# A change to a kernel

A Trainium2 kernel in raw Bass. Each change is traced through the code before it is run; then its result is given, and at the end why.

## The inputs

From the reference program:

~~~python
kernel_name = 'mk_adj_preln_d2_adj_128_8f1b4a'
~~~

The reference program's inputs, by name, type and shape:

~~~text
x: float32 [16, 1024, 128]
adj: float32 [1024, 1024]
L0_gnn_weight: float32 [128, 128]
L0_gnn_bias: float32 [128]
L1_gnn_w3_w: float32 [128, 256]
L1_gnn_w3_b: float32 [128]
L1_gnn_u3_w: float32 [128, 128]
L1_gnn_u3_b: float32 [128]
L1_gnn_w4_w: float32 [128, 256]
L1_gnn_w4_b: float32 [128]
L1_gnn_w5_w: float32 [128, 256]
L1_gnn_w5_b: float32 [128]
L1_gnn_u5_w: float32 [128, 128]
L1_gnn_u5_b: float32 [128]
~~~

## The kernel

This version passes the check below. Parts that the changes do not touch are left out, as marked.

~~~python
import concourse.bass as bass
from concourse import mybir
from contextlib import ExitStack
def gnn_kernel(nc, x, adj, w0, b0, w3, b3, u3, c3, w4, b4, w5, b5, u5, c5, out):
    F32 = mybir.dt.float32
    F16 = mybir.dt.float16
    I32 = mybir.dt.int32
    ACT = mybir.ActivationFunctionType
    ALU = mybir.AluOpType
    BATCHES, NODES, D = x.shape
    P = 128
    BLOCKS = NODES // P
    HALF = NODES // 2
    HB = BLOCKS // 2
    GROUPS = BATCHES // 4
    STEPS = 5
    END = STEPS - 1
    ROUNDS = 2 + 2 * STEPS
    EPS = 1e-5
    K_A0, K_S1, K_S2, K_A1, K_S3, K_B1, K_S4 = range(7)
    KS = 7
    STEP_ORDER = (K_A0, K_S1, K_S2, K_A1, K_S3, K_B1, K_S4)
    LAYER_ORDER = (K_A0, K_S1, K_S2, K_S3, K_A1, K_B1, K_S4)
    FIRST_ORDER = (K_A0, K_A1, K_S1, K_S2, K_S3, K_B1, K_S4)
    K_Y12 = KS
    DIRECT = ((0, K_A0, K_A1), (2, K_A0, K_A1), (3, K_Y12, K_S4), (1, K_Y12, K_S4))
    DIRECT_RANK = {0: 0, 2: 1, 3: 2, 1: 3}
    PLACE = {K_A0: 0, K_A1: 1, K_B1: 3, K_S2: 4, K_S4: 5, K_S3: 6, K_S1: 7}
    QUARTERS = (0, 3, 2, 1)
    POS = {0: 0, 3: 1, 2: 2, 1: 3}
    SIDES = (slice(0, 4, 3), slice(1, 3))
    SCALE16 = 1024.0
    TOP_EXP = 12
    M_SCALE = 2.0 ** -21
    M_EXP = 10 - 21
    EXP_UNIT = float(1 << 23)
    LEAST_EXP = 37.0
    NEWTON_STEPS = 3
    MOMENT_OPS = 6 + 4 * NEWTON_STEPS
    OPENING_OPS = 5 + 3 * NEWTON_STEPS
    RSQRT_GUESS = float(0x5F3759DF)
# ... lines 42 to 45 left out
    with ctx:
        def sb(name, shape, dt=F32):
            return ctx.enter_context(nc.sbuf_tensor(name, shape, dt))
        def two(name, shape, dt=F32):
            return [sb(f"{name}_{s}", shape, dt) for s in range(2)]
        def bank(name):
            return ctx.enter_context(nc.psum_tensor(name, [P, HALF], F32))
        def sem(name):
            return ctx.enter_context(nc.semaphore(name))
# ... lines 55 to 74 left out
        GATES, CAND = range(2)
# ... lines 76 to 81 left out
        BZ, BR, BV = range(3)
# ... lines 83 to 97 left out
        END_PLACE = ((0, 1, 2, 3), (0, 4, 2, 7))
        END_PARTS = ((slice(0, 2), slice(2, 4)), (slice(0, 8, 4), slice(2, 8, 5)))
# ... lines 100 to 120 left out
        ps_a, ps_b, ps_c = bank("ps_a"), bank("ps_b"), bank("ps_c")
        ps_u = [bank(f"ps_u{k}") for k in range(3)]
        ps_v = [bank(f"ps_v{k}") for k in range(2)]
        U_BANK = {0: ps_u[0], 3: ps_u[1], 2: ps_u[2], 1: ps_u[0]}
        V_BANK = {0: ps_v[0], 3: ps_v[1], 2: ps_v[0], 1: ps_v[1]}
        L_BANK = {0: ps_v[0], 3: ps_v[1], 2: ps_u[0], 1: ps_u[1]}
        END_BANK = {0: ps_u[0], 3: ps_u[1], 2: ps_u[2], 1: ps_a}
        ps_adj = ps_u + ps_v
        P_BANK = {K_A0: ps_a, K_S1: ps_c, K_S2: ps_a, K_A1: ps_b, K_S3: ps_a, K_B1: ps_a, K_S4: ps_c}
        OPENS = (K_A0, K_S1, K_A1)
        def direct_bank(g, q):
            return (ps_a, ps_b, ps_c)[(DIRECT_RANK[q] + g) % 3]
        w0_in = sem("w0_in")
        weights_in = sem("weights_in")
# ... lines 135 to 160 left out
        first_in = [[sem(f"first_in{s}{k}") for k in range(2)] for s in range(2)]
        prod_done = sem("prod_done")
        r_done = sem("r_done")
        z_done = sem("z_done")
# ... lines 165 to 174 left out
        evac_done = sem("evac_done")
# ... lines 176 to 187 left out
        m_lo_done = sem("m_lo_done")
# ... lines 189 to 206 left out
        def quarter(t, q):
            return t[:, HB * q:HB * (q + 1), :]
        def flat(t):
            return t.rearrange("p b d -> p (b d)")
        def rows(t, b0_, k0):
            return t[:, b0_:b0_ + HB, :].rearrange("p b (q k) -> p b q k", k=BLOCKS)[:, :, :, k0:k0 + HB]
        A11, A12 = rows(adj_in, 0, 0), rows(adj_in, 0, HB)
        A21, A22 = rows(adj_in, HB, 0), rows(adj_in, HB, HB)
        T_ROWS = {K_A0: A11, K_A1: A12, K_Y12: A21, K_S4: A22, K_S1: A11, K_S2: t2_rows, K_S3: A21, K_B1: A12}
        T_ORDER = (K_A0, K_A1, K_Y12, K_S4, K_S1, K_S2, K_S3, K_B1)
        def t_block(half, k):
            return y12[half] if k == K_Y12 else (t_hi, t_lo)[half][:, k, :, :]
        T_RANK = {k: n for n, k in enumerate(T_ORDER)}
        T_SUMMED = {K_S1: 1, K_S2: 2, K_S3: 3, K_B1: 4}
        def all_rounds(layer, step):
            layer(0, 0)
            layer(0, 1)
            for p in range(GROUPS):
                for t in range(END):
                    step(p, t, 0)
                    step(p, t, 1)
                if p + 1 < GROUPS:
                    layer(p + 1, 0)
                step(p, END, 0)
                if p + 1 < GROUPS:
                    layer(p + 1, 1)
                step(p, END, 1)
        def final(p):
            return p == GROUPS - 1
        def layer_before(p, t, slot):
            if slot == 0 and t == 0 and p == 0:
                return 0, 1
            if t == END and not final(p):
                return p + 1, slot
            return None
        def n_step(p, t, slot):
            return 2 * STEPS * p + 2 * t + slot
        def n_sum(p, t, slot):
            return 2 * END * p + 2 * t + slot
        def n_layer(p, slot):
            return 2 * p + slot
        def in_ny(p, slot):
            return slot == (0 if p > 0 else 1)
        def g_step(p, t, slot):
            return ROUNDS * p + 2 + 2 * t + slot + (slot + 1 if t == END and not final(p) else 0)
        def g_layer(p, slot):
            return slot if p == 0 else ROUNDS * (p - 1) + 10 + 2 * slot
        def made(g, k, order=STEP_ORDER):
            return KS * g + order.index(k) + 1
        def made_direct(g, q):
            return KS * (g + 1) if DIRECT_RANK[q] == 3 else KS * g + DIRECT_RANK[q] + 1
        def step_of(s):
            p, rest = divmod(s, 2 * STEPS)
            return p, rest // 2, rest % 2
        def order_of(p, t, slot):
            return FIRST_ORDER if p == 0 and t == 0 and slot == 0 else STEP_ORDER
        def sums_made(s):
            p, t, slot = step_of(s)
            return n_sum(p, t, slot) + 1 if t < END else 2 * END * (p + 1)
        def steps_ahead(p, t, slot, dt, to_slot):
            return t == dt and slot == to_slot and not final(p)
        def moments(e, p, layer, slot):
            n, op = n_layer(p, slot), moment_op[layer]
            c = MOMENT_OPS * n
            st, v, t, r, g = stats[slot], var_eps[slot], newton[slot], rstd[slot], gap[slot]
            def wait_apart(done):
                e.wait_ge(op, c + done)
                e.sem_inc(moment_asked, 1)
            e.wait_ge(stats_done[layer], n + 1)
            e.tensor_tensor(mean[slot][:, :], st[:, :, 1], st[:, :, 4], op=ALU.add)
            e.tensor_tensor(g[:, :], st[:, :, 1], st[:, :, 4], op=ALU.subtract)
            e.tensor_tensor(v[:, :], st[:, :, 2], st[:, :, 5], op=ALU.add).then_inc(op, 1)
            e.wait_ge(op, c + 1)
            e.tensor_tensor(g[:, :], g[:, :], g[:, :], op=ALU.mult)
# ... lines 281 to 331 left out
        def n_place_free(e, p, layer, slot, part):
            ks = ((K_A0, K_A1), (K_B1,), (K_S1, K_S2), (K_S3, K_S4))[part]
            if layer == 0 and slot == 1 and p > 0:
                e.wait_ge(prod_done, max(made(g_layer(p, 0), k, LAYER_ORDER) for k in ks))
            elif layer == 0 and p > 1:
                e.wait_ge(prod_done, KS * (g_step(p - 1, 0, 0) + 1))
                e.wait_ge(out_ready, 4 * (p - 1))
            elif layer == 0 and p > 0:
                e.wait_ge(prod_done, KS * (g_step(0, 0, 1) + 1))
                for k in range(2):
                    e.wait_ge(first_in[1][k], 4 * 16)
            elif layer == 1 and slot == 0 and p > 0:
                e.wait_ge(prod_done, max(made(g_layer(p, 1), k, LAYER_ORDER) for k in ks))
            elif layer == 1 and slot == 1 and p > 0:
                e.wait_ge(prod_done, max(made(g_step(p - 1, END, 1), k) for k in ks))
            elif layer == 1 and slot == 1:
                e.wait_ge(prod_done, KS * (g_layer(0, 1) + 1))
        block = ctx.enter_context(nc.Block())
        @block.sync
        def _(sp):
            def batches(p, slot):
                return slice(4 * p + 2 * slot, 4 * p + 2 * slot + 2)
            def load_x(p, slot):
                n = n_layer(p, slot)
                if n == 3:
                    sp.wait_ge(t_lo_done, (KS + 1) * HB)
                if n >= 4:
                    sp.wait_ge(stored[n % 4], 16 * (n // 4))
                sp.dma_start(xr[n % 4].rearrange("p (n b) d -> p n (b d)", n=2),
                             x_dram[:, batches(p, slot), :]).then_inc(x_loaded[n % 4], 16)
            def store(p, slot):
                n = n_layer(p, slot)
                sp.wait_ge(out_ready, 2 * n + 2)
                sp.dma_start(out_dram[:, batches(p, slot), :],
                             xr[n % 4].rearrange("p (n b) d -> p n (b d)", n=2)
                             ).then_inc(stored[n % 4], 16)
            def turn(p, t, slot, g):
                s, e = n_step(p, t, slot), n_sum(p, t, slot)
                if t == 0 and slot == 0:
                    for k in range(2):
                        sp.wait_ge(first_in[1][k], 4 * 16 * (p + 1))
                for k, hi_done, hi, lo_done, lo in (
                        (K_A0, (h16_hi_done, 2 * s + 1), h16_hi[slot][:, 0, :],
                         (h16_lo_done, 2 * s + 1), h16_lo[slot][:, 0, :]),
                        (K_S1, (s16_hi_done, 2 * e + 1), s16_hi[:, 0, :], (s16_lo_done, 2 * e + 1), s16_lo[:, 0, :]),
                        (K_S2, (s16_hi_done, 2 * e + 1), s16_hi[:, 1, :], (s16_lo_done, 2 * e + 1), s16_lo[:, 1, :]),
                        (K_A1, (h16_hi_done, 2 * s + 2), h16_hi[slot][:, 1, :],
                         (h16_lo_done, 2 * s + 2), h16_lo[slot][:, 1, :]),
                        (K_S3, (s16_hi_done, 2 * e + 2), s16_hi[:, 2, :], (s16_lo_done, 2 * e + 2), s16_lo[:, 2, :]),
                        (K_B1, (h16_hi_done, 2 * s + 1), h16_hi[slot][:, 3, :],
                         (h16_lo_done, 2 * s + 1), h16_lo[slot][:, 3, :]),
                        (K_S4, (s16_hi_done, 2 * e + 2), s16_hi[:, 3, :], (s16_lo_done, 2 * e + 2), s16_lo[:, 3, :])):
                    sp.wait_ge(prod_done, made(g, k))
                    sp.wait_ge(*hi_done)
                    sp.dma_start_transpose(nx_hi[:, PLACE[k], :, :], hi).then_inc(turned_hi[k], 16)
                    sp.wait_ge(*lo_done)
                    sp.dma_start_transpose(nx_lo[:, PLACE[k], :, :], lo).then_inc(turned_lo[k], 16)
            def turn_end(p, slot):
                s = n_step(p, END, slot)
                if slot == 0:
                    for k in (K_S1, K_S2, K_S3, K_S4):
                        sp.wait_ge(turned_hi[k], 16 * 2 * END * (p + 1))
                        sp.wait_ge(turned_lo[k], 16 * 2 * END * (p + 1))
                else:
                    for k in range(2):
                        sp.wait_ge(first_in[0][k], 4 * 16 * (p + 2))
                for q in QUARTERS:
                    done, place = 2 * s + 1 + POS[q] // 2, END_PLACE[slot][q]
                    if slot == 1 and q != 2:
                        sp.wait_ge(prod_done, made(g_step(p + 1, 0, 0), {0: K_A0, 3: K_S1, 1: K_S2}[q]))
                    sp.wait_ge(h16_hi_done, done)
                    sp.dma_start_transpose(n16_hi[slot][:, place, :, :], h16_hi[slot][:, q, :]
                                           ).then_inc(last_hi_in[q] if final(p) else end_hi_in[q // 2], 16)
                    sp.wait_ge(h16_lo_done, done)
                    sp.dma_start_transpose(n16_lo[slot][:, place, :, :], h16_lo[slot][:, q, :]
                                           ).then_inc(last_lo_in[q] if final(p) else end_lo_in[q // 2], 16)
            def turn_first(p, slot):
                n = n_layer(p, slot)
                if p > 0:
                    for k in range(2):
                        sp.wait_ge(end_hi_in[k], 2 * 16 * (n - 1))
                        sp.wait_ge(end_lo_in[k], 2 * 16 * (n - 1))
                for q in range(4):
                    for done, source, dest in ((n_hi_done[1], ny_hi if in_ny(p, slot) else nx_hi, h16_hi[slot]),
                                               (n_lo_done[1], ny_lo if in_ny(p, slot) else nx_lo, h16_lo[slot])):
                        sp.wait_ge(done, 4 * n + 1 + q // 2)
                        sp.dma_start_transpose(dest[:, q, :].rearrange("p (b n) -> p b n", b=HB),
                                               flat(source[:, q, :, :])).then_inc(first_in[slot][q // 2], 16)
            load_x(0, 0)
            for b in range(BLOCKS):
                sp.dma_start(adj_in[:, b, :], adj_dram[b, :, :]).then_inc(adj_in_done[b], 16)
            load_x(0, 1)
            def layer(p, slot):
                if p == 0 and slot == 1:
                    turn_first(0, 0)
                elif slot == 1:
                    turn_end(p - 1, 0)
            def step(p, t, slot):
                g = g_step(p, t, slot)
                if t == 0 and slot == 0 and p > 0:
                    store(p - 1, 0)
                    turn_end(p - 1, 1)
                if t == 0 and slot == 1:
                    turn_first(p, 1)
                if steps_ahead(p, t, slot, 1, 0):
                    load_x(p + 1, 0)
                if t == 2 and slot == 1 and p > 0:
                    store(p - 1, 1)
                if steps_ahead(p, t, slot, 2, 1):
                    load_x(p + 1, 1)
                if t == END and slot == 1:
                    if final(p):
                        turn_end(p, 0)
                    else:
                        turn_first(p + 1, 0)
                elif t == END:
                    turn(p, t - 1, 1, g)
                elif slot == 1:
                    turn(p, t, 0, g)
                elif t > 0:
                    turn(p, t - 1, 1, g)
            all_rounds(layer, step)
            n = n_layer(GROUPS - 1, 0)
            for k, batch in enumerate((1, 0)):
                sp.wait_ge(out_ready, 2 * n + 1 + k)
                sp.dma_start(out_dram[:, BATCHES - 4 + batch, :], xr[n % 4][:, BLOCKS * batch:BLOCKS * (batch + 1), :
                                                                            ].rearrange("p b d -> p (b d)")
                             ).then_inc(stored[n % 4], 16)
            n = n_layer(GROUPS - 1, 1)
            for q in QUARTERS:
                sp.wait_ge(out_ready, 2 * n + 1 + POS[q])
                sp.dma_start(out_dram[:, BATCHES - 2 + q // 2, (q % 2) * HB * D:(q % 2 + 1) * HB * D],
                             flat(quarter(xr[n % 4], q))).then_inc(stored[n % 4], 16)
            for k in range(4):
                sp.wait_ge(stored[k], 16 * (GROUPS // 2 + {n % 4: 3, (n - 1) % 4: 1}.get(k, 0)))
        @block.gpsimd
        def _(pool):
# ... lines 469 to 499 left out
            def bias_x(p, slot):
                n = n_layer(p, slot)
                pool.wait_ge(b0_in, 16)
                pool.wait_ge(y_ready[0], 4 * n + 4)
                pool.dma_start(xr[n % 4], b0_rows[:, :].unsqueeze(1).to_broadcast([P, 2 * BLOCKS, D]),
                               accum_op=ALU.add).then_inc(x_biased[slot], 16)
            def normalise_late(slot):
                n = n_layer(0, slot)
                pool.wait_ge(moment_op[1], MOMENT_OPS * (n + 1))
                pool.wait_ge(n_lo_done[slot], 8 - 4 * slot)
                for b in range(2 * HB, 4 * HB):
                    last = nc.gpsimd.tensor_scalar(ysc[:, b, :], xr[n][:, b, :], rstd[slot][:, b:b + 1],
                                                   shift[slot][:, b:b + 1], ALU.mult, ALU.add)
                last.then_inc(y_late_op, 1)
                pool.wait_ge(y_late_op, slot + 1)
                nc.gpsimd.tensor_scalar(ysc[:, 2 * HB:4 * HB, :], ysc[:, 2 * HB:4 * HB, :], 0.0, None, ALU.max
                                        ).then_inc(y_late_done, 1)
# ... lines 517 to 533 left out
        def _(pe):
# ... lines 535 to 549 left out
            def transpose_weights():
                pe.wait_ge(w_scaled, 1)
                pe.wait_ge(t_lo_done, HB * (T_RANK[K_S1] + 1))
                pe.wait_ge(m_lo_done, 3)
                for k in range(1, 6):
                    last = nc.tensor.transpose((ps_v[1], ps_c)[k // 5][:, (k - 1) % 4 * D:((k - 1) % 4 + 1) * D],
                                               w_raw[:, k, :], ident[:, :])
                last.then_inc(wT_done, 1)
            def block_product(k, a_hi, a_lo, js=range(HB)):
                opens, o = k in OPENS, P_BANK[k]
                for j in js:
                    for n, (a, b) in enumerate(((a_hi, t_hi), (a_hi, t_lo), (a_lo, t_hi))):
                        last = nc.tensor.matmul(o[:, :], a[:, PLACE[k], j, :], b[:, k, j, :],
                                                start=(opens and j == 0 and n == 0), stop=(j == HB - 1 and n == 2),
                                                skip_group_check=not opens)
                if js[-1] == HB - 1:
                    last.then_inc(prod_done, 1)
            def bank_free(g, k):
                if g == 2 and k in (K_A0, K_A1):
                    pe.wait_ge(m_lo_done, 4 * g - (1 if k == K_A0 else 0))
                elif k == K_A0 and g > 0:
                    pe.wait_ge(m_lo_done, 4 * (g - 1) + 1 + POS[2])
                elif k == K_S1 and g > 0:
                    pe.wait_ge(c_done, 3 * g)
                elif k == K_S2:
                    pe.wait_ge(evac_done, 3 * g + 1)
                elif k == K_S3:
                    pe.wait_ge(evac_done, 3 * g + 2)
                elif k == K_B1:
                    pe.wait_ge(evac_done, 3 * g + 3)
                elif k == K_S4:
                    pe.wait_ge(c_done, 3 * g + 2)
            def direct_product(g, q):
                o = direct_bank(g, q)
                if g == 0 and DIRECT_RANK[q] == 3:
                    pe.wait_ge(m_lo_done, 1)
                elif g == 1:
                    pe.wait_ge(m_lo_done, DIRECT_RANK[q] + 2)
                batch = q // 2
                for half, k in enumerate(DIRECT[DIRECT_RANK[q]][1:]):
                    pe.wait_ge(t_hi_done, HB * (T_RANK[k] + 1))
# ... lines 591 to 593 left out
                    for j in range(HB):
                        for n, (a, b) in enumerate(((ny_hi, 0), (ny_hi, 1), (ny_lo, 0))):
                            last = nc.tensor.matmul(o[:, :], a[:, 4 * g + q - q % 2 + half, j, :],
                                                    t_block(b, k)[:, j, :], start=(half == 0 and j == 0 and n == 0),
                                                    stop=(half == 1 and j == HB - 1 and n == 2))
                last.then_inc(prod_done, KS - 3 if DIRECT_RANK[q] == 3 else 1)
            def split_count(n, k):
                return 4 * n + {K_A0: 1, K_A1: 1, K_B1: 2, K_S1: 3, K_S2: 3, K_S3: 4, K_S4: 4}[k]
            def layer_product(p, slot, k, js=range(HB)):
                n = n_layer(p, slot)
                if js[0] == 0:
                    bank_free(g_layer(p, slot), k)
                    pe.wait_ge(n_hi_done[0], split_count(n, k))
                    pe.wait_ge(n_lo_done[0], split_count(n, k))
                block_product(k, ny_hi, ny_lo, js)
            def rest_of_layer(p, slot):
                layer_product(p, slot, K_S1)
                layer_product(p, slot, K_S2)
                layer_product(p, slot, K_A1, range(HB // 2))
                layer_product(p, slot, K_S3)
                layer_product(p, slot, K_A1, range(HB // 2, HB))
                layer_product(p, slot, K_B1)
                layer_product(p, slot, K_S4)
            def step_product(p, t, slot, k):
                bank_free(g_step(p, t, slot), k)
                if p == 0 and t == 0 and slot == 0:
                    pe.wait_ge(t_hi_done, HB * (T_RANK[k] + 1))
# ... lines 621 to 633 left out
            def product(bank_out, w, a_hi, a_lo, q, start=True, stop=True, reopen=False):
                nc.tensor.matmul(bank_out[:, :], w_hi[:, w, :], a_hi[:, q, :], start=start, stop=False,
                                 skip_group_check=reopen)
                nc.tensor.matmul(bank_out[:, :], w_hi[:, w, :], a_lo[:, q, :], start=False, stop=False,
                                 skip_group_check=reopen)
                return nc.tensor.matmul(bank_out[:, :], w_lo[:, w, :], a_hi[:, q, :], start=False, stop=stop,
                                        skip_group_check=reopen)
            def u_product(slot, q):
                product(U_BANK[q], UZR, h16_hi[slot], h16_lo[slot], q, stop=False)
            def r_product(g, q):
                pe.wait_ge(m_hi_done, 4 * g + POS[q] + 1)
                pe.wait_ge(m_lo_done, 4 * g + POS[q] + 1)
                product(U_BANK[q], WR, m_hi, m_lo, q, start=False).then_inc(r_done, 1)
            def z_product(s, q):
                pe.wait_ge(r_ready, 4 * s + POS[q] + 1)
                product(U_BANK[q], WZR, m_hi, m_lo, q, start=False, reopen=True).then_inc(z_done, 1)
            def v_product(s, q):
                if 4 * s + POS[q] >= 2:
                    pe.wait_ge(cand_ready, 4 * s + POS[q] - 1)
                product(V_BANK[q], WV, m_hi, m_lo, q, stop=False)
                pe.wait_ge(rh_hi_done, 4 * s + POS[q] + 1)
                pe.wait_ge(rh_lo_done, 4 * s + POS[q] + 1)
                product(V_BANK[q], UV, rh_hi, rh_lo, q, start=False).then_inc(v_done, 1)
            def layer_out(p, slot, q):
                g, n = g_layer(p, slot), n_layer(p, slot)
                pe.wait_ge(m_hi_done, 4 * g + (DIRECT_RANK if p == 0 else POS)[q] + 1)
                pe.wait_ge(m_lo_done, 4 * g + (DIRECT_RANK if p == 0 else POS)[q] + 1)
                for k in range(HB):
                    c = slice(k * P, (k + 1) * P)
                    out_block = L_BANK[q][:, k * D:(k + 1) * D]
                    nc.tensor.matmul(out_block, m_hi[:, q, c], w_hi[:, L0, :], start=True, stop=False)
                    nc.tensor.matmul(out_block, m_hi[:, q, c], w_lo[:, L0, :], start=False, stop=False)
                    last = nc.tensor.matmul(out_block, m_lo[:, q, c], w_hi[:, L0, :], start=False, stop=True)
                last.then_inc(l0_done, 1)
            def layer(p, slot):
                if p == 0 and slot == 0:
                    transpose_rows(K_A0)
                    transpose_rows(K_A1, range(1))
                    pe.wait_ge(top_op, 4)
                    nc.tensor.matmul(ps_c[:, 0:2 * P], ones[:, :], top_diag[:, :, :].rearrange("p k n -> p (k n)"),
                                     start=True, stop=True).then_inc(top_spread, 1)
                    transpose_rows(K_A1, range(1, HB))
                    direct_product(0, 0)
                    transpose_rows(K_Y12)
# ... lines 678 to 680 left out
                    direct_product(0, 3)
                    transpose_rows(K_S1)
                    direct_product(0, 1)
                    transpose_rows(K_S2)
                    transpose_weights()
                elif p == 0:
                    direct_product(1, 0)
                    pe.wait_ge(w_hi_done, 2)
                    pe.wait_ge(w_lo_done, 2)
                    pe.wait_ge(t_hi_done, HB * (T_RANK[K_S2] + 1))
                    pe.wait_ge(t_lo_done, HB * (T_RANK[K_S2] + 1))
                    for q in QUARTERS:
                        layer_out(0, 0, q)
# ... lines 694 to 703 left out
                else:
                    s = n_step(p - 1, END, 0) if slot == 1 else n_step(p - 1, END - 1, 1)
                    layer_product(p, slot, K_A0)
                    v_product(s, 2)
                    v_product(s, 1)
                    rest_of_layer(p, slot)
            def step(p, t, slot):
                g, s, before = g_step(p, t, slot), n_step(p, t, slot), layer_before(p, t, slot)
                step_product(p, t, slot, K_A0)
                if before is None:
                    v_product(s - 1, 2)
                    v_product(s - 1, 1)
                else:
# ... lines 717 to 719 left out
                    for q in QUARTERS[3:] if p == 0 and t == 0 else QUARTERS:
                        layer_out(*before, q)
                if order_of(p, t, slot) == FIRST_ORDER:
                    step_product(p, t, slot, K_A1)
                    step_product(p, t, slot, K_S1)
                    step_product(p, t, slot, K_S2)
                else:
                    step_product(p, t, slot, K_S1)
                    step_product(p, t, slot, K_S2)
                    step_product(p, t, slot, K_A1)
                step_product(p, t, slot, K_S3)
                if t == 0:
# ... lines 732 to 762 left out
            def turn_kept(q):
                pe.wait_ge(kept_done, POS[q] + 1)
                for k in range(HB):
                    c = slice(k * P, (k + 1) * P)
                    nc.tensor.matmul(END_BANK[q][:, c], h[1][:, q, c], minus_ident, start=(k == 0), stop=True,
                                     skip_group_check=(k > 0))
            def turn_moved(q):
                pe.wait_ge(moved_done, POS[q] + 1)
                for k in range(HB):
                    c = slice(k * P, (k + 1) * P)
                    last = nc.tensor.matmul(END_BANK[q][:, c], cand[:, q, c], ident[:, :], start=False,
                                            stop=True, skip_group_check=True)
                last.then_inc(end_done, 1)
            def turn_state(q):
                pe.wait_ge(last_h_done, POS[q] + 1)
                for k in range(HB):
                    c = slice(k * P, (k + 1) * P)
                    last = nc.tensor.transpose(END_BANK[q][:, c], cand[:, q, c], ident[:, :])
                last.then_inc(end_done, 1)
# ... lines 782 to 788 left out
        def _(act):
# ... lines 790 to 800 left out
            def round_rows(k, js=range(HB)):
                for j in js:
                    unit = HB * T_RANK[k] + j
                    act.wait_ge(adjT_done, unit + 1)
                    nc.scalar.activation(t_block(0, k)[:, :, j * P:(j + 1) * P],
                                         ps_adj[unit % len(ps_adj)][:, :].rearrange("p (i q) -> p i q", q=P),
                                         ACT.Identity, scale=top_scale[:, 0:1]).then_inc(t_hi_done, 1)
            def round_weights():
                act.wait_ge(w0_in, 16)
                nc.scalar.activation(w_hi[:, L0, :], w_raw[:, L0, :], ACT.Identity, scale=top_scale[:, 1:2]
                                     ).then_inc(w_hi_done, 1)
            def round_turned_weights():
                act.wait_ge(wT_done, 1)
                nc.scalar.activation(w_hi[:, 1:5, :].rearrange("p k d -> p (k d)"), ps_v[1][:, :], ACT.Copy)
                nc.scalar.activation(w_hi[:, 5, :], ps_c[:, 0:D], ACT.Copy).then_inc(w_hi_done, 1)
            def ysc_free(p, layer, slot):
                if layer == 0 and slot == 0 and p > 0:
                    act.wait_ge(n_lo_done[1], 4 * n_layer(p - 1, 1) + 4)
                elif layer == 0 and slot == 1:
                    act.wait_ge(n_lo_done[0], 4 * n_layer(p, 0) + 4)
                elif layer == 1 and slot == 0:
                    act.wait_ge(n_lo_done[0], 4 * n_layer(p, 1) + 4)
                elif layer == 1 and slot == 1:
                    act.wait_ge(n_lo_done[1], 4 * n_layer(p, 0) + 4)
            def normalise(p, layer, slot, quarters=range(4)):
                n = n_layer(p, slot)
                act.wait_ge(moment_op[layer], MOMENT_OPS * (n + 1))
                if quarters[0] == 0:
                    ysc_free(p, layer, slot)
                source = xr[n % 4]
                for q in quarters:
                    for b in range(HB * q, HB * (q + 1)):
                        last = nc.scalar.activation(ysc[:, b, :], source[:, b, :], ACT.Relu,
                                                    bias=shift[slot][:, b:b + 1], scale=rstd[slot][:, b:b + 1])
                    last.then_inc(y_ready[layer], 3 if p == 0 and layer == 1 and q == 1 else 1)
            def round_n(p, layer, slot, part):
                n, dest = n_layer(p, slot), nx_hi if layer == 1 and not in_ny(p, slot) else ny_hi
                rows4 = ysc[:, :, :].rearrange("p (q b) d -> p q (b d)", q=4)
                dest8 = dest[:, :, :, :].rearrange("p k b d -> p k (b d)")
                if part < 2:
                    act.wait_ge(y_ready[layer], 4 * n + 2 * part + 2)
                else:
                    act.wait_ge(n_sum_done[layer], 4 * n + part + 1)
                if p == 0 and layer == 1 and part == 1:
                    act.wait_ge(y_late_done, slot + 1)
                n_place_free(act, p, layer, slot, part)
                at = ((slice(0, 2), slice(0, 2)), (slice(3, 4), slice(3, 4)) if layer == 0 else
                      (slice(2, 4), slice(2, 4)), (slice(0, 4, 3), slice(4, 8, 3)), (slice(1, 3), slice(5, 7)))[part]
                if layer == 0 and p == 0:
                    at = (slice(2 * part, 2 * part + 2), slice(4 * slot + 2 * part, 4 * slot + 2 * part + 2))
                nc.scalar.activation(dest8[:, at[1], :], rows4[:, at[0], :], ACT.Copy
                                     ).then_inc(n_hi_done[layer], 2 if layer == 0 and p == 0 else 1)
            def round_h(s, slot, side):
                act.wait_ge(h_ready, 2 * s + side + 1)
                nc.scalar.activation(h16_hi[slot][:, SIDES[side], :], h[slot][:, SIDES[side], :], ACT.Copy
                                     ).then_inc(h16_hi_done, 1)
            def round_s(p, t, slot, part):
                e = n_sum(p, t, slot)
                act.wait_ge(s_done, 4 * e + 2 * part + 2)
                for k in ((K_S1, K_S2), (K_S3, K_S4))[part]:
                    if e > 0:
                        act.wait_ge(turned_hi[k], 16 * e)
                if p > 0 and t == 0 and slot == 0:
                    act.wait_ge(out_ready, 4 * p - 2)
                nc.scalar.activation(s16_hi[:, 2 * part:2 * part + 2, :], state_sum[:, 2 * part:2 * part + 2, :],
                                     ACT.Copy).then_inc(s16_hi_done, 1)
            def evacuate(g, s, n, order=STEP_ORDER):
                k, q = ((K_A0, 0), (K_S2, 1), (K_S3, 3))[n]
                act.wait_ge(prod_done, made(g, k, order))
                if s > 0:
                    act.wait_ge(h_ready, 2 * (s - 1) + 1 + POS[q] // 2)
                if g > 2:
                    act.wait_ge(m_lo_done, 4 * (g - 1) + POS[q] + 1)
                nc.scalar.activation(m_sum[:, q, :], ps_a[:, :], ACT.Copy).then_inc(evac_done, 1)
            def round_m(g, q, order=STEP_ORDER):
                if g < 2:
                    if g == 1:
                        act.wait_ge(l0_done, POS[q] + 1)
                    act.wait_ge(prod_done, made_direct(g, q))
                    source = direct_bank(g, q)[:, :]
                elif q == 2:
                    act.wait_ge(prod_done, made(g, K_B1, order))
                    source = ps_a[:, :]
                else:
# ... lines 885 to 887 left out
            def candidate(s, q):
                act.wait_ge(v_done, 4 * s + POS[q] + 1)
                nc.scalar.activation(cand[:, q, :], V_BANK[q][:, :], ACT.Tanh,
                                     bias=bias[:, BV:BV + 1], scale=w_inv[:, CAND:CAND + 1]).then_inc(cand_ready, 1)
            def sigmoid_r(s, q):
                act.wait_ge(r_done, 4 * s + POS[q] + 1)
                nc.scalar.activation(rh[:, q, :], U_BANK[q][:, :], ACT.Sigmoid, bias=bias[:, BR:BR + 1],
                                     scale=w_inv[:, GATES:GATES + 1]).then_inc(r_ready, 1)
            def sigmoid_z(s, q):
                act.wait_ge(z_done, 4 * s + POS[q] + 1)
                if q == 0 and s > 0:
                    act.wait_ge(zdiff_done, 2 * s)
                    act.wait_ge(s16_lo_done, 2 * sums_made(s - 1))
                nc.scalar.activation(z[:, q, :], U_BANK[q][:, :], ACT.Sigmoid, bias=bias[:, BZ:BZ + 1],
                                     scale=w_inv[:, GATES:GATES + 1]).then_inc(z_ready, 1)
            def round_rh(s, q):
                act.wait_ge(rh_done, 4 * s + POS[q] + 1)
                nc.scalar.activation(rh_hi[:, q, :], rh[:, q, :], ACT.Copy).then_inc(rh_hi_done, 1)
            def layer(p, slot):
                g = g_layer(p, slot)
                if p == 0 and slot == 0:
                    normalise(0, 0, 0)
                    act.wait_ge(top_ready, 1)
                    round_rows(K_A0)
                    round_n(0, 0, 0, 0)
                    round_rows(K_A1)
                    round_n(0, 0, 0, 1)
                    round_rows(K_Y12)
# ... lines 916 to 920 left out
                    round_n(0, 0, 1, 0)
                    round_rows(K_S1)
                    normalise(0, 0, 1, range(2, 4))
                    round_m(g, 3)
                    round_n(0, 0, 1, 1)
                    round_m(g, 1)
                    round_rows(K_S2)
                    round_turned_weights()
                    act.wait_ge(bias_done, 1)
                elif p == 0:
                    round_m(g, 0)
                    round_m(g, 2)
# ... lines 933 to 940 left out
                else:
# ... lines 942 to 947 left out
                    candidate(s, 1)
                    evacuate(g, s + 1, 0, LAYER_ORDER)
                    round_h(s, other, 0)
                    evacuate(g, s + 1, 1, LAYER_ORDER)
                    round_h(s, other, 1)
                    if slot == 0:
                        normalise(p, 0, 1, range(1))
                    evacuate(g, s + 1, 2, LAYER_ORDER)
                    round_m(g, 0, LAYER_ORDER)
                    round_m(g, 3, LAYER_ORDER)
# ... lines 958 to 967 left out
            def step(p, t, slot):
                g, s, before = g_step(p, t, slot), n_step(p, t, slot), layer_before(p, t, slot)
                first0, first1 = t == 0 and slot == 0, t == 0 and slot == 1
                if before is None:
                    before_t = t if slot == 1 else (t - 1) % STEPS
                    before_p = p if s % (2 * STEPS) > 0 else p - 1
                    sums = before_t < END
                    candidate(s - 1, 3)
                    if steps_ahead(p, t, slot, 2, 1):
                        normalise(p + 1, 0, 0, range(1))
                    if steps_ahead(p, t, slot, 3, 0):
                        normalise(p + 1, 0, 0, range(2, 3))
                    if first0:
                        normalise(p, 1, 1, range(2))
                    if first1:
                        round_n(p, 1, 1, 3)
                    candidate(s - 1, 2)
                    candidate(s - 1, 1)
                    evacuate(g, s, 0)
                    round_h(s - 1, 1 - slot, 0)
                    if steps_ahead(p, t, slot, 2, 1):
                        normalise(p + 1, 0, 0, range(1, 2))
                    if steps_ahead(p, t, slot, 3, 0):
                        normalise(p + 1, 0, 0, range(3, 4))
                    if first0:
                        normalise(p, 1, 1, range(2, 3))
                    round_h(s - 1, 1 - slot, 1)
                    evacuate(g, s, 1)
                    if sums:
                        round_s(before_p, before_t, 1 - slot, 0)
                        round_s(before_p, before_t, 1 - slot, 1)
                    if first0:
                        round_n(p, 1, 1, 0)
                        normalise(p, 1, 1, range(3, 4))
                        round_n(p, 1, 1, 1)
                else:
                    if t == 0:
                        round_n(p, 1, 0, 3)
                    if t == END and slot == 0:
                        normalise(p + 1, 0, 1, range(2, 4))
                    if t == END and slot == 1:
                        round_n(p + 1, 1, 0, 0)
                        normalise(p + 1, 1, 0, range(2, 4))
                    evacuate(g, s, 0, order_of(p, t, slot))
                    if t == END and slot == 0:
                        round_n(p + 1, 0, 1, 0)
                        round_n(p + 1, 0, 1, 1)
                    if t == END and slot == 1:
                        round_n(p + 1, 1, 0, 1)
                    evacuate(g, s, 1, order_of(p, t, slot))
                    if t == 0:
                        round_m(g, 0)
                evacuate(g, s, 2, order_of(p, t, slot))
                if p > 0 or not first0:
                    round_m(g, 0)
# ... lines 1023 to 1066 left out
        def _(dve):
            def block_top(b):
                dve.wait_ge(adj_in_done[b], 16)
                last = nc.vector.tensor_reduce(block_max[:, b:b + 1], adj_in[:, b, :], axis=mybir.AxisListType.X,
                                               op=ALU.max, apply_absolute_value=True)
                if b == BLOCKS - 1:
                    last.then_inc(top_op, 1)
# ... lines 1074 to 1100 left out
            def sum_rows(k):
                if k == K_S1:
                    dve.wait_ge(adjT_done, HB)
                    nc.vector.tensor_sub(A11, A21, A11).then_inc(t_sum_done, 1)
                elif k == K_S2:
                    dve.wait_ge(t_sum_done, 1)
                    nc.vector.tensor_sub(t2_rows, A22, A11).then_inc(t_sum_done, 1)
                elif k == K_S3:
                    dve.wait_ge(adjT_done, 3 * HB)
                    nc.vector.tensor_sub(A21, A22, A21).then_inc(t_sum_done, 1)
# ... lines 1111 to 1114 left out
            def rest_rows(k, js=range(HB)):
                for j in js:
                    unit = HB * T_RANK[k] + j
                    dve.wait_ge(t_hi_done, unit + 1)
                    hi, lo = (t_block(half, k)[:, :, j * P:(j + 1) * P] for half in range(2))
                    nc.vector.scalar_tensor_tensor(
                        out=lo, in0=ps_adj[unit % len(ps_adj)][:, :].rearrange("p (i q) -> p i q", q=P),
                        scalar=top_scale[:, 0:1], in1=hi, op0=ALU.mult, op1=ALU.subtract
                        ).then_inc(t_lo_done, 1)
            def sum_weights():
                dve.wait_ge(weights_in, 5 * 16)
                nc.vector.tensor_add(w_raw[:, WZR:WV + 1, :], w_in[:, 0:6:2, :], w_in[:, 1:6:2, :]
                                     ).then_inc(w_sum, 1)
                dve.wait_ge(w_sum, 1)
                nc.vector.tensor_sub(w_raw[:, WZR, :], w_raw[:, WZR, :], w_raw[:, WR, :]).then_inc(w_sum, 1)
                dve.wait_ge(w_sum, 2)
                nc.vector.tensor_reduce(w_max[:, :], w_raw[:, WZR:UV + 1, :], axis=mybir.AxisListType.X, op=ALU.max,
                                        apply_absolute_value=True).then_inc(w_maxed, 1)
            def sum_biases():
                dve.wait_ge(biases_in, 5 * 16)
                nc.vector.tensor_add(bias[:, BZ:BZ + 1], bias_in[:, 0:1], bias_in[:, 1:2])
                nc.vector.tensor_add(bias[:, BR:BR + 1], bias_in[:, 2:3], bias_in[:, 1:2])
                nc.vector.tensor_add(bias[:, BV:BV + 1], bias_in[:, 3:4], bias_in[:, 4:5]).then_inc(bias_done, 1)
            def rest_weights():
                dve.wait_ge(w_hi_done, 1)
                nc.vector.scalar_tensor_tensor(out=w_lo[:, L0, :], in0=w_raw[:, L0, :], scalar=top_scale[:, 1:2],
                                               in1=w_hi[:, L0, :], op0=ALU.mult, op1=ALU.subtract
                                               ).then_inc(w_lo_done, 1)
            def rest_turned_weights():
                dve.wait_ge(w_hi_done, 2)
                nc.vector.tensor_sub(w_lo[:, 1:5, :].rearrange("p k d -> p (k d)"), ps_v[1][:, :],
                                     w_hi[:, 1:5, :].rearrange("p k d -> p (k d)"))
                nc.vector.tensor_sub(w_lo[:, 5, :], ps_c[:, 0:D], w_hi[:, 5, :]).then_inc(w_lo_done, 1)
            def statistics0(p, slot):
                n = n_layer(p, slot)
                source = xr[n % 4]
                dve.wait_ge(x_loaded[n % 4], 16 * (n // 4 + 1))
                for b in range(2 * BLOCKS):
                    last = nc.vector.bn_stats(stats[slot][:, b, :], source[:, b, :])
                last.then_inc(stats_done[0], 1)
# ... lines 1155 to 1158 left out
                def quarter_stats(q):
                    dve.wait_ge(x1_ready, 4 * n + POS[q] + 1)
                    for b in range(HB * q, HB * (q + 1)):
                        last = nc.vector.bn_stats(stats[slot][:, b, :], x1[:, b, :])
                    if POS[q] == 3:
                        last.then_inc(stats_done[1], 1)
# ... lines 1165 to 1199 left out
            def first_h(p, slot, parts=range(2)):
                for k in parts:
                    part = (slice(None), slice(2 * k, 2 * k + 2), slice(None))
                    dve.wait_ge(first_in[slot][k], 4 * 16 * (p + 1))
                    nc.vector.tensor_add(h[slot][part], h16_hi[slot][part], h16_lo[slot][part]
                                         ).then_inc(h_first_done, 1)
            def sum_m(g, q, order=STEP_ORDER):
                k, bank_in, evac = {0: (K_A1, ps_b, 1), 3: (K_S3, ps_c, 3), 1: (K_S4, ps_c, 2)}[q]
                dve.wait_ge(evac_done, 3 * g + evac)
                dve.wait_ge(prod_done, made(g, k, order))
                nc.vector.tensor_add(m_sum[:, q, :], bank_in[:, :], m_sum[:, q, :]).then_inc(c_done, 1)
            def rest_m(g, q):
                dve.wait_ge(m_hi_done, 4 * g + (DIRECT_RANK if g < 2 else POS)[q] + 1)
                source = ps_a[:, :] if q == 2 else m_sum[:, q, :]
                if g < 2:
                    source = direct_bank(g, q)[:, :]
                nc.vector.scalar_tensor_tensor(out=m_lo[:, q, :], in0=source, scalar=M_SCALE, in1=m_hi[:, q, :],
                                               op0=ALU.mult, op1=ALU.subtract).then_inc(m_lo_done, 1)
            def new_state(s, slot, side):
                part = (slice(None), SIDES[side], slice(None))
                dve.wait_ge(cand_ready, 4 * s + 2 * side + 2)
                nc.vector.scalar_tensor_tensor(out=cand[part], in0=cand[part], scalar=SCALE16, in1=h[slot][part],
                                               op0=ALU.mult, op1=ALU.subtract).then_inc(diff_done, 1)
                dve.wait_ge(z_ready, 4 * s + 2 * side + 2)
                dve.wait_ge(diff_done, 2 * s + side + 1)
                nc.vector.tensor_mul(cand[part], cand[part], z[part]).then_inc(zdiff_done, 1)
                dve.wait_ge(zdiff_done, 2 * s + side + 1)
                nc.vector.tensor_add(h[slot][part], h[slot][part], cand[part]).then_inc(h_ready, 1)
            def rest_h16(s, slot, side):
                part = (slice(None), SIDES[side], slice(None))
                dve.wait_ge(h16_hi_done, 2 * s + side + 1)
                nc.vector.tensor_sub(h16_lo[slot][part], h[slot][part], h16_hi[slot][part]).then_inc(h16_lo_done, 1)
# ... lines 1232 to 1245 left out
            def rest_s(e, part):
                two_of = (slice(None), slice(2 * part, 2 * part + 2), slice(None))
                dve.wait_ge(s16_hi_done, 2 * e + part + 1)
                for k in ((K_S1, K_S2), (K_S3, K_S4))[part]:
                    if e > 0:
                        dve.wait_ge(turned_lo[k], 16 * e)
                nc.vector.tensor_sub(s16_lo[two_of], state_sum[two_of], s16_hi[two_of]).then_inc(s16_lo_done, 1)
            def times_h(s, slot, q):
                dve.wait_ge(r_ready, 4 * s + POS[q] + 1)
                nc.vector.tensor_mul(rh[:, q, :], rh[:, q, :], h[slot][:, q, :]).then_inc(rh_done, 1)
            def rest_rh(s, q):
                dve.wait_ge(rh_hi_done, 4 * s + POS[q] + 1)
                nc.vector.tensor_sub(rh_lo[:, q, :], rh[:, q, :], rh_hi[:, q, :]).then_inc(rh_lo_done, 1)
            def output(p, slot, high, batch):
                n = n_layer(p, slot)
                x1 = xr[n % 4][:, BLOCKS * batch:BLOCKS * (batch + 1), :].rearrange("p (q b) d -> p q (b d)", q=2)
                part = (n16_hi if high else n16_lo)[slot][:, END_PARTS[slot][batch], :, :].rearrange("p q b d -> p q (b d)")
                dve.wait_ge((end_hi_in if high else end_lo_in)[batch], 2 * 16 * (n + 1))
                if high:
                    dve.wait_ge(out_lo_ready, 2 * n + batch + 1)
                nc.vector.scalar_tensor_tensor(out=x1, in0=part, scalar=1.0 / SCALE16, in1=x1, op0=ALU.mult,
                                               op1=ALU.add).then_inc(out_ready if high else out_lo_ready, 1)
# ... lines 1268 to 1280 left out
            def keep(s, q):
                dve.wait_ge(z_ready, 4 * s + POS[q] + 1)
                nc.vector.scalar_tensor_tensor(out=h[1][:, q, :], in0=z[:, q, :], scalar=1.0, in1=h[1][:, q, :],
                                               op0=ALU.subtract, op1=ALU.mult).then_inc(kept_done, 1)
            def move(s, q):
                dve.wait_ge(cand_ready, 4 * s + POS[q] + 1)
                nc.vector.scalar_tensor_tensor(out=cand[:, q, :], in0=cand[:, q, :], scalar=SCALE16, in1=z[:, q, :],
                                               op0=ALU.mult, op1=ALU.mult).then_inc(moved_done, 1)
            def last_h(q):
                dve.wait_ge(kept_done, POS[q] + 1)
                dve.wait_ge(moved_done, POS[q] + 1)
                nc.vector.tensor_sub(cand[:, q, :], cand[:, q, :], h[1][:, q, :]).then_inc(last_h_done, 1)
# ... lines 1293 to 1509 left out
_INS = ["x", "adj", "L0_gnn_weight", "L0_gnn_bias", "L1_gnn_w3_w", "L1_gnn_w3_b", "L1_gnn_u3_w", "L1_gnn_u3_b",
        "L1_gnn_w4_w", "L1_gnn_w4_b", "L1_gnn_w5_w", "L1_gnn_w5_b", "L1_gnn_u5_w", "L1_gnn_u5_b"]
def kernel(**inputs):
# ... lines 1513 to 1518 left out
    for name in _INS:
        a = _np.ascontiguousarray(inputs[name])
        arrays[f"in_{name}_dram"] = a
        args.append(nc.dram_tensor(f"in_{name}_dram", a.shape, _mybir.dt.from_np(a.dtype), kind="ExternalInput").ap())
    shape = inputs["x"].shape
    args.append(nc.dram_tensor("out_0_dram", shape, _mybir.dt.float32, kind="ExternalOutput").ap())
# ... lines 1525 to 1528 left out
~~~

## The check

Each version is built for the chip and then run in the instruction-level simulator with its race detector on. The run must end, and the outputs must be finite and agree with the reference within bounds. A version can fail by a data race, a semaphore race, a deadlock, NaN or inf, wrong values, a read of memory that it has not written, or a refusal by the build. The simulator fills memory that was never written with NaN and refuses most reads of bytes that still belong to an earlier tile. The race detector takes semaphore waits and drains, with what follows from them, as order. Queue order serves between TensorE's matmuls and transposes, except in the row-tile case below; on another engine it does not order a compute instruction's write after an earlier compute instruction's read, whatever the distance. It also counts as data races, when nothing orders them, two engines on one PSUM bank and 32-partition quadrant, reads included; two matmuls from different row tiles of one tiling mode into one bank and quadrant; and two Pool instructions in which different Q7 cores both read or both write the same 16 partitions, the cores being counted from each operand's start partition. A wait on an engine's compute instruction covers its earlier compute instructions. Most reads of SBUF or PSUM bytes last written under another tensor's name are refused, padding included.

## Change 1, to the kernel above

~~~diff
--- before.py
+++ after.py
@@ -259,7 +259,7 @@
             p, rest = divmod(s, 2 * STEPS)
             return p, rest // 2, rest % 2
         def order_of(p, t, slot):
-            return FIRST_ORDER if p == 0 and t == 0 and slot == 0 else STEP_ORDER
+            return FIRST_ORDER if t == 0 else STEP_ORDER
         def sums_made(s):
             p, t, slot = step_of(s)
             return n_sum(p, t, slot) + 1 if t < END else 2 * END * (p + 1)
@@ -365,7 +365,7 @@
                 sp.dma_start(out_dram[:, batches(p, slot), :],
                              xr[n % 4].rearrange("p (n b) d -> p n (b d)", n=2)
                              ).then_inc(stored[n % 4], 16)
-            def turn(p, t, slot, g):
+            def turn(p, t, slot, g, order=STEP_ORDER):
                 s, e = n_step(p, t, slot), n_sum(p, t, slot)
                 if t == 0 and slot == 0:
                     for k in range(2):
@@ -381,7 +381,7 @@
                         (K_B1, (h16_hi_done, 2 * s + 1), h16_hi[slot][:, 3, :],
                          (h16_lo_done, 2 * s + 1), h16_lo[slot][:, 3, :]),
                         (K_S4, (s16_hi_done, 2 * e + 2), s16_hi[:, 3, :], (s16_lo_done, 2 * e + 2), s16_lo[:, 3, :])):
-                    sp.wait_ge(prod_done, made(g, k))
+                    sp.wait_ge(prod_done, made(g, k, order))
                     sp.wait_ge(*hi_done)
                     sp.dma_start_transpose(nx_hi[:, PLACE[k], :, :], hi).then_inc(turned_hi[k], 16)
                     sp.wait_ge(*lo_done)
@@ -398,7 +398,8 @@
                 for q in QUARTERS:
                     done, place = 2 * s + 1 + POS[q] // 2, END_PLACE[slot][q]
                     if slot == 1 and q != 2:
-                        sp.wait_ge(prod_done, made(g_step(p + 1, 0, 0), {0: K_A0, 3: K_S1, 1: K_S2}[q]))
+                        sp.wait_ge(prod_done, made(g_step(p + 1, 0, 0), {0: K_A0, 3: K_S1, 1: K_S2}[q],
+                                                    FIRST_ORDER))
                     sp.wait_ge(h16_hi_done, done)
                     sp.dma_start_transpose(n16_hi[slot][:, place, :, :], h16_hi[slot][:, q, :]
                                            ).then_inc(last_hi_in[q] if final(p) else end_hi_in[q // 2], 16)
@@ -447,7 +448,7 @@
                 elif t == END:
                     turn(p, t - 1, 1, g)
                 elif slot == 1:
-                    turn(p, t, 0, g)
+                    turn(p, t, 0, g, order_of(p, t, slot))
                 elif t > 0:
                     turn(p, t - 1, 1, g)
             all_rounds(layer, step)
@@ -569,7 +570,7 @@
                     pe.wait_ge(m_lo_done, 4 * g - (1 if k == K_A0 else 0))
                 elif k == K_A0 and g > 0:
                     pe.wait_ge(m_lo_done, 4 * (g - 1) + 1 + POS[2])
-                elif k == K_S1 and g > 0:
+                elif k in (K_S1, K_A1) and g > 0:
                     pe.wait_ge(c_done, 3 * g)
                 elif k == K_S2:
                     pe.wait_ge(evac_done, 3 * g + 1)
~~~

### Trace

Step 1. The hunks in order.
- `order_of` returns FIRST_ORDER for every t == 0, in any group and either slot. Before, it did so only for p = 0, t = 0, slot 0. It sets the order of PE products and any `made` count that receives it.
- `turn` gains `order=STEP_ORDER`, and its wait becomes `made(g, k, order)`. This touches prod_done and the nx_hi/nx_lo places.
- `turn_end`, slot 1, counts with FIRST_ORDER for g_step(p+1, 0, 0). This touches prod_done and the n16 tiles.
- SP `step`, slot 1 below END, passes `order_of(p, t, slot)` to `turn`.
- `bank_free` makes K_A1 wait c_done >= 3g, as K_S1 does. This touches ps_b and c_done.

Step 2. The counts. With KS = 7, STEP_ORDER gives A0 7g+1, S1 7g+2, S2 7g+3, A1 7g+4, S3 7g+5, B1 7g+6, S4 7g+7. FIRST_ORDER gives A0 7g+1, A1 7g+2, S1 7g+3, S2 7g+4, then the same last three. So only A1, S1 and S2 change number. Any waiter for one of these in a t = 0 step must be given the new order.

Step 3. Which steps move? PE `step` tests `if order_of(p, t, slot) == FIRST_ORDER:` and then issues A1, S1, S2. Step (0,0,0) has g_step = 2 and already did so. Step (0,0,1) has g = 3 and s = 1, and is new. For p = 1, step (1,0,0) has g = 14 and step (1,0,1) has g = 15; both are new. Steps with t >= 1 keep the old order.

Step 4. Is ps_b free when A1 starts earlier? K_A1 opens ps_b, and its printed reader is `sum_m(g, 0)`, which increments c_done. The new wait at g = 3 is c_done >= 9, which covers the three sums of round 2 if each round adds three. That is the same count K_S1 already waits for in this round, and A1 now stands one product before S1. At g = 2 the first branch takes K_A0 and K_A1 with m_lo_done 7 and 8, as before. The wait needs only sums of earlier rounds, so it adds no cycle with this round's evacuations. The wait also applies to A1 in layer rounds and t >= 1 rounds. There S1 has passed the same threshold, so it costs nothing. In layer rounds LAYER_ORDER puts S1 before A1 too.

Step 5. SP `turn`. At step (0,0,1) it is `turn(0, 0, 0, 3, FIRST_ORDER)`. It waits for A0 at 22, S1 at 24, S2 at 25, A1 at 23, S3 at 26, and so on. Each matches the product that reads that place of nx. At step (0,1,0) it is `turn(0, 0, 1, 4)`, whose g belongs to t = 1, so the default STEP_ORDER is right. The END calls use g of t = END and are right as well. For p = 1, t = 0, slot 0, `step` calls `turn_end(0, 1)`; its waits at g = 14 are A0 99, S1 101, S2 102 with FIRST_ORDER, the true numbers.

Step 6. `n_place_free` uses LAYER_ORDER for layer rounds, whole rounds such as `KS * (g_step(0, 0, 1) + 1)`, and `made(g_step(p - 1, END, 1), k)`, where t = END. None of these counts a single product of a t = 0 step, so they survive.

Step 7. ACT's evacuations. `evacuate(g, s, n, order=STEP_ORDER)` picks `((K_A0, 0), (K_S2, 1), (K_S3, 3))[n]`, waits `made(g, k, order)`, and copies ps_a into m_sum. n = 0 and n = 2 have the same number in both orders. n = 1 waits for S2, whose number moved. Which order does ACT `step` pass? For (0,0,1), `layer_before` reaches neither return with a value: slot is 1 and t is not END. So `before is None`, and the printed call there is `evacuate(g, s, 1)` with no order. The diff leaves it alone. The other branch does pass `order_of(p, t, slot)`, but only steps such as (0,0,0) reach it.

Step 8. The numbers at g = 3: `evacuate(3, 1, 1)` waits prod_done >= 24. PE now completes A0 at 22, A1 at 23, S1 at 24 and S2 at 25. The wait therefore passes when S1 is done, with S2 not covered. S2 goes to ps_a by P_BANK with 4-byte accumulation over the whole bank, and `bank_free` asks only evac_done >= 10, which evacuate(3, 1, 0) supplies. PE and ACT can thus be on ps_a, all quadrants, together.

Step 9. Does another wait of ACT cover S2? `evacuate` waits h_ready 2·0+1+POS[1]//2 = 2 and m_lo_done >= 4·2+3+1 = 12, which belong to step 0 and round 2. Before it, `round_h(0, 0, 1)` waits h_ready >= 2. That state needs cand from v_product(0, 1), which PE issues after A0 and before A1. `round_n(0, 1, 1, 3)` waits prod_done 14. None reaches 25 by the printed lines.

Step 10. Could DVE carry the order indirectly? `sum_m(g, 0)` with the default order would wait 7g+4 = 25, and if DVE ran it before `new_state(0, 0, 1)`, h_ready 2 would imply S2. DVE's step body is left out, so this is not settled by print. It would make the state of step 0 wait on a product of the next round, though, and nothing in `new_state` needs that. If the order is passed there, the wait is only 23 and covers nothing of S2.

Step 11. What does the early read cause? PE does not hang: S3 waits evac_done 3g+2, which now comes early, and S3 then adds to ps_a as usual. So no deadlock follows. m_sum[:, 1] would lack part of S2, giving wrong values, but the unordered access comes first. The Trainium skill's PSUM page says that TensorE writing and ScalarE reading one bank and quadrant at once is a collision, which hardware does not arbitrate. Queue order on PE gives ACT nothing.

Step 12. The same fault recurs at (1,0,0), g = 14: `before` is None, evacuate waits 101, and S2 completes at 102. It recurs at g = 15 as well.

Step 13. Weighing: c_done, SP's turns and `turn_end` close. The unaltered `evacuate(g, s, 1)` in the `before is None` branch counts S2 by the old order and releases at S1. The forecast is a data race on ps_a between K_S2's matmuls and ACT's copy, first at step (0,0,1). Wrong values rank behind it; the only escape would be an unseen DVE ordering.

Verdict before the run: it fails with a data race (chance of passing: 4 in 100).

### Result

The version failed with a data race.

~~~text
PsumBankConflict: PSUM bank conflict (core 0): Activation READ(ps_a) and the earlier PE WRITE(ps_a) both use PSUM bank 0, partitions 0-31, and nothing orders them: the earlier instruction is PE instruction #614 and engine Activation is only synchronized with PE instructions through #602.
Prior Instruction I-3134 :  PE Matmult out=[dt.float32@ps_a_set:[[512, 128], [1, 512]]] in=[dt.float16@t_hi_set+5632:[[14336, 128], [1, 512]], dt.float16@ny_lo_set+2432:[[4096, 128], [1, 128]]] start_tensor_calc=False stop_tensor_calc=True tile_size=(128, 128) tile_position=(0, 0)  update:S[prod_done]++1
Current Instruction I-11837 : ACT Activation wait:S[m_lo_done]>=12 out=[dt.float32@rh_set+512:[[2048, 128], [1, 512]]] in=[dt.float32@ps_a_set:[[512, 128], [1, 512]], 0, 1, 0] func=ActivationFunctionType.Copy  update:S[evac_done]++1
~~~

## Trying a fix

Step 8 found it: ACT's read of `ps_a`, with `m_lo_done` >= 12 and `evac_done`, is `evacuate(3, 1, 1)`. PE #614, twelve matmuls past #602, fits K_S2's end after K_S1's. The unaltered call counts 24 where FIRST_ORDER needs 25; it must receive the step's order.

~~~diff
--- before.py
+++ after.py
@@ -994,5 +994,5 @@
                         normalise(p, 1, 1, range(2, 3))
                     round_h(s - 1, 1 - slot, 1)
-                    evacuate(g, s, 1)
+                    evacuate(g, s, 1, order_of(p, t, slot))
                     if sums:
                         round_s(before_p, before_t, 1 - slot, 0)
~~~

The wait becomes 25 at g = 3, 102 at g = 14 and 109 at g = 15, each covering S2; steps with t >= 1 keep their count. S2 needs only the first evacuation of its round, so no cycle arises. The other evacuations have equal counts in both orders. The DVE callers of `sum_m` are left out, but a default K_A1 wait of 7g+4 still covers A1. A hidden count of S1 or S2 is the remaining risk. Chance of passing: 85 in 100.

The patched version passed the check.

The pass confirms that the shared order closes this race and that the check met no other fault behind it; the patched version was not run on a chip. It cures the fault: the copy waits for S2 itself, PE keeps A1 early, and nothing of the change is given up.

"S2 needs only the first evacuation of its round" is too narrow: `bank_free` asks that, but PE's queue also puts S2 behind S1 and its `c_done` wait.

## Why change 1 failed

The Trainium skill's PSUM page gives the rule: two engines on one bank and quadrant at once is PSUM_COLLISION, with wrong data. A wait on a count covers a product only if that many completions include it in the order in which PE issues them.

Before the change, slot-1 and later-group t = 0 steps issued STEP_ORDER, so the default count in `evacuate` was S2's own.

A chip would be harmed whenever the two overlap, and an early copy also misses partial sums (not run).

The trace in hindsight. The forecast was right. Steps 7 and 8 decided it. Step 9 rightly found no other cover in the printed waits. Step 10 left open whether left-out DVE code orders S2; "nothing orders them" settles that.

Step 5 has a false side claim: "Each matches the product that reads that place of nx". At g = 3 the message shows S2 reading ny_lo, as `in_ny(0, 1)` says, so there the waits guard no nx read by that round. Its counts 22 to 26 are right. Step 2's "must be given the new order" is too strict for A1: its default count 7g+4 comes after its completion at 7g+2, so that wait still covers it; only for S1 and S2 is the default count one too low.

Step 4's "if each round adds three" rests on left-out lines. Step 12's recurrences at g = 14 and 15 recount correctly; the failing run stopped before them, and in the patched version they wait for 102 and 109.

To carry over. When a change reorders products that share one counting semaphore, recompute every wait that derives its count from a position in the order, in each branch and engine. A call that keeps a default order can wait for a different product.
